# A change to a kernel

A Trainium2 kernel in raw Bass. Each change is traced through the code before it is run; then its result is given, and at the end why.

## The inputs

From the reference program:

~~~python
kernel_name = 'mk_gps_d2_gnn_r16_a771d1'
~~~

The reference program's inputs, by name, type and shape:

~~~text
x: float32 [625, 1024]
src: int32 [20000]
dst: int32 [20000]
edge_type_8: int32 [20000]
L0_gnn_weight: float32 [8, 1024, 1024]
L0_gnn_root: float32 [1024, 1024]
L0_gnn_bias: float32 [1024]
L0_gnn_w_gate: float32 [2048, 1024]
L0_gnn_b_gate: float32 [1024]
L0_mix_Wq: float32 [1024, 1024]
L0_mix_bq: float32 [1024]
L0_mix_Wk: float32 [1024, 1024]
L0_mix_bk: float32 [1024]
L0_mix_Wv: float32 [1024, 1024]
L0_mix_bv: float32 [1024]
L0_mix_Wo: float32 [1024, 1024]
L0_mix_bo: float32 [1024]
L0_ffn_q_nw: float32 [255, 1024]
L0_ffn_q_nb: float32 [255]
L0_ffn_q_w1: float32 [256, 1024, 16]
L0_ffn_q_b1: float32 [256, 16]
L0_ffn_q_w2: float32 [256, 16, 1024]
L0_ffn_q_b2: float32 [256, 1024]
L0_ffn_k_nw: float32 [255, 1024]
L0_ffn_k_nb: float32 [255]
L0_ffn_k_w1: float32 [256, 1024, 16]
L0_ffn_k_b1: float32 [256, 16]
L0_ffn_k_w2: float32 [256, 16, 1024]
L0_ffn_k_b2: float32 [256, 1024]
L0_ffn_v_nw: float32 [255, 1024]
L0_ffn_v_nb: float32 [255]
L0_ffn_v_w1: float32 [256, 1024, 16]
L0_ffn_v_b1: float32 [256, 16]
L0_ffn_v_w2: float32 [256, 16, 1024]
L0_ffn_v_b2: float32 [256, 1024]
L0_ffn_f_nw: float32 [255, 1024]
L0_ffn_f_nb: float32 [255]
L0_ffn_f_w1: float32 [256, 1024, 16]
L0_ffn_f_b1: float32 [256, 16]
L0_ffn_f_w2: float32 [256, 16, 1024]
L0_ffn_f_b2: float32 [256, 1024]
L1_gnn_W: float32 [1024, 1024]
L1_gnn_b: float32 [1024]
L1_mix_Wq: float32 [1024, 1024]
L1_mix_bq: float32 [1024]
L1_mix_Wk: float32 [1024, 1024]
L1_mix_bk: float32 [1024]
L1_mix_Wv: float32 [1024, 1024]
L1_mix_bv: float32 [1024]
L1_mix_Wo: float32 [1024, 1024]
L1_mix_bo: float32 [1024]
L1_ffn_index_b: int32 [128]
L1_ffn_index_t: int32 [128]
L1_ffn_sw1: float32 [512, 1024]
L1_ffn_sb1: float32 [512]
L1_ffn_sw2: float32 [512, 1024]
L1_ffn_sb2: float32 [512]
L1_ffn_sw3: float32 [1024, 512]
L1_ffn_sb3: float32 [1024]
L1_ffn_s_ln_g: float32 [512]
L1_ffn_s_ln_b: float32 [512]
L1_ffn_sg_w: float32 [1, 1024]
L1_ffn_sg_b: float32 [1]
L1_ffn_eg_w: float32 [8, 1024]
L1_ffn_eg_b: float32 [8]
L1_ffn_exp_bias: float32 [8]
L1_ffn_ew1: float32 [8, 512, 1024]
L1_ffn_eb1: float32 [8, 512]
L1_ffn_ew2: float32 [8, 512, 1024]
L1_ffn_eb2: float32 [8, 512]
L1_ffn_ew3: float32 [8, 1024, 512]
L1_ffn_eb3: float32 [8, 1024]
L1_ffn_sel_ln_g: float32 [512]
L1_ffn_sel_ln_b: float32 [512]
~~~

## The kernel

This version passes the check below. Parts that the changes do not touch are left out, as marked.

~~~python
from contextlib import ExitStack
import concourse.bass as bass
from concourse import mybir
F32 = mybir.dt.float32
F32R = mybir.dt.float32r
F16 = mybir.dt.float16
I32 = mybir.dt.int32
U32 = mybir.dt.uint32
ALU = mybir.AluOpType
ACT = mybir.ActivationFunctionType
AX = mybir.AxisListType
N = 625
NT = 5
TP = 628
TH = 314
D = 1024
KD = 8
NE = 20000
EJ = 160
# ... lines 20 to 22 left out
ROWS = [128, 128, 128, 128, 113]
# ... lines 24 to 31 left out
class Lane:
    def __init__(self, sem, soft=False):
        self.sem, self.n, self.steps, self.passed, self.soft = sem, 0, [], {}, soft
    def wait(self, *tickets):
        for sem, v in flat(tickets):
            k = id(sem)
            if self.passed.get(k, 0) < v:
                self.passed[k] = v
                self.steps.append(lambda e, s=sem, v=v: e.wait_ge(s, v))
    def do(self, fn, *tickets):
        self.wait(*tickets)
        self.n += 1
        self.steps.append(lambda e: fn(e).then_inc(self.sem, 1))
        return (self.sem, self.n)
# ... lines 46 to 49 left out
        before, sem, ticket = slot.next(self)
# ... lines 51 to 54 left out
        before, sem, ticket = slot.next(self)
# ... lines 56 to 75 left out
class Chain:
    def __init__(self, sem, dsem, flag, ready, lanes, entry):
        self.sem, self.dsem, self.flag, self.ready, self.lanes, self.entry = sem, dsem, flag, ready, lanes, entry
# ... lines 79 to 85 left out
    def queue(self):
        for lane in self.lanes:
            lane.wait(self.ready)
            lane.steps.append(lambda e, lane=lane: self.run(e, lane))
    def run(self, e, lane):
        v = self.value[id(lane)] = e.value_load(self.flag, min_val=0, max_val=1)
        with e.If(v > 0):
            for sem, n in flat(self.entry):
                e.wait_ge(sem, n)
            base = dmas = 0
# ... lines 96 to 104 left out
            e.wait_ge(self.sem, base)
        e.end_ifs()
    def steps(self, e, lane, steps, base, dmas, i):
        d = 0
        for k, (l, fn, is_dma) in enumerate(steps):
            d += is_dma
            if l is lane:
                e.wait_ge(self.sem, base + k)
# ... lines 113 to 125 left out
class Carve:
    def __init__(self, mem, start, end):
        self.mem, self.at, self.end = mem, start, end
    def both(self, words):
        at = slice(self.at, self.at + words)
        self.at += words
        assert self.at <= self.end
        return self.mem.f[:, at], self.mem.r[:, at]
    def __call__(self, words, dt=F32):
        f, r = self.both(words)
        return r if dt is F32R else f if dt is F32 else f.bitcast(dt)
# ... lines 137 to 145 left out
        before = (c.sem, c.n) if c.n else None
# ... lines 147 to 153 left out
        self.sem, self.size, self.have, self.at = sem, size, {False: [], True: []}, {False: 0, True: 0}
# ... lines 155 to 162 left out
def tt(L, out, a, b, op, *w):
    return L.do(lambda e: e.tensor_tensor(out, a, b, op), *w)
def ts(L, out, a, s1, op0, *w, s2=None, op1=None):
    if op1 is None:
        return L.do(lambda e: e.tensor_scalar(out, a, s1, None, op0=op0), *w)
    return L.do(lambda e: e.tensor_scalar(out, a, s1, s2, op0=op0, op1=op1), *w)
def stt(L, out, a, s, b, op0, op1, *w):
    return L.do(lambda e: e.scalar_tensor_tensor(out, a, s, b, op0=op0, op1=op1), *w)
def cpy(L, out, a, *w):
    return L.do(lambda e: e.tensor_copy(out, a), *w)
def acopy(L, out, a, *w):
    return L.do(lambda e: e.copy(out, a), *w)
def act(L, out, a, f, *w, bias=0.0, scale=1.0, accum=None):
    return L.do(lambda e: e.activation(out, a, f, bias=bias, scale=scale, accum_out=accum), *w)
def red(L, out, a, op, *w):
    return L.do(lambda e: e.tensor_reduce(out, a, axis=AX.X, op=op), *w)
def recip(L, out, a, *w):
    return L.do(lambda e: e.reciprocal(out, a), *w)
def mset(L, out, v, *w):
    return L.do(lambda e: e.memset(out, v), *w)
def mm(L, out, lhsT, rhs, start, stop, report=False):
    fn = lambda e: e.matmul(out, lhsT, rhs, start=start, stop=stop)
    if report:
        return L.do(fn)
    L.quiet(fn)
def tr(L, out, in_, ident, report=False):
# ... lines 189 to 192 left out
class Kernel:
    def __init__(self, nc, ctx, I, out, upto):
        self.nc, self.ctx, self.I, self.out, self.upto = nc, ctx, I, out, upto
        sem = lambda n: ctx.enter_context(nc.semaphore(n))
        self.V, self.A, self.T, self.P, self.S = [Lane(sem("count_" + n), n == "gpsimd") for n in
                                                  ("vector", "scalar", "tensor", "gpsimd", "sync")]
        self.sem = sem
# ... lines 200 to 206 left out
        self.Y = sb("Y", 10240)
        self.G = sb("G", 14336)
        self.C = sb("C", 2200)
        self.ps = ctx.enter_context(nc.psum_tensor("ps", [128, 8, 512], F32))
        self.cpos = 0
        self.bank = [None] * 8
# ... lines 213 to 216 left out
        self.due, self.turn, self.share = [], 0, 0
# ... lines 218 to 221 left out
    def const(self, words, dt=F32):
        c = Carve(self.C, self.cpos, 2200)
        a = c(words, dt)
        self.cpos = c.at
        return a
# ... lines 227 to 242 left out
    def split(self):
        s, d = self.inload.pop(0)
        hi = self.ring.r[:, s * 4096:s * 4096 + 2048]
        raw = self.ring[:, s * 4096 + 2048:(s + 1) * 4096]
        lo = self.ring.r[:, s * 4096 + 2048:(s + 1) * 4096]
        a = acopy(self.A, hi, raw, d)
        n = 2048 - self.share
        v = [tt(self.V, lo[:, :n], raw[:, :n], hi[:, :n], ALU.subtract, a)]
        if self.share:
            v.append(tt(self.P, lo[:, n:], raw[:, n:], hi[:, n:], ALU.subtract, a))
        self.inring.append((hi, lo, v, s))
    def prep(self, n):
        while self.load():
            pass
        while self.inload and len(self.inring) < n:
            self.split()
    def pop(self, ahead=2):
        self.prep(1 + ahead)
        return self.inring.pop(0)
# ... lines 262 to 268 stand in the diff
        self.iota = self.const(320, F16)
        self.iotap = self.const(1)
# ... lines 271 to 299 stand in the diff
        self.ready = ts(P, self.valid, self.tok1, float(N), ALU.is_le, w, pads)
    def stats(self, x, M, st, mv, *w):
        V = self.V
        V.wait(*w)
        a = V.do(lambda e: e.bn_stats(st[:M, 0:6], x[:M, 0:512]))
        b = V.do(lambda e: e.bn_stats(st[:M, 6:12], x[:M, 512:1024]))
        return V.do(lambda e: e.bn_aggr(mv[:M, 0:2], st[:M, 0:12].rearrange("p (a b) -> p a b", a=2)), b)
    def newton(self, r, v, eps, tmp, *w):
        V = self.V
        a = stt(V, tmp, v, eps, r, ALU.add, ALU.mult, *w)
        a = stt(V, tmp, tmp, -0.5, r, ALU.mult, ALU.mult, a)
# ... lines 311 to 333 stand in the diff
            T.wait(self.bank[b])
            for k in range(4):
                pe = tr(T, self.ps[:, b, k * 128:k * 128 + M], src[:M, (4 * q + k) * 128:(4 * q + k + 1) * 128],
                        self.ident[:M, :M], report=k == 3)
            p = self.ps[:, b, :].rearrange("p (b c) -> p b c", c=128)[:, :, :M]
            c = (slice(None), slice(4 * q, 4 * q + 4), slice(t * 128, t * 128 + M))
            a = acopy(self.A, hi[c], p, pe)
            v = tt(self.V, lo[c], p, hi[c], ALU.subtract, a)
            self.bank[b] = v
            out += [a, v]
        return out
    def defer(self, n, fn):
        self.due.append([n, fn])
    def tick(self):
        for d in self.due:
            d[0] -= 1
        while self.due and self.due[0][0] <= 0:
            self.due.pop(0)[1]()
    def product(self, h, groups, stat, evac, banks, *w, after=None, piece=None, need=None):
        T = self.T
        def unit(g, t, chunk):
            hi, lo, v, s = chunk
# ... lines 356 to 364 left out
            for kk in range(4):
                xh, xl = stat(g * 4 + kk)
                xh, xl = xh[:, t * 128:t * 128 + M], xl[:, t * 128:t * 128 + M]
# ... lines 368 to 396 left out
    def joint(self, units):
        chunks = {}
        for t in range(NT):
            for i, unit in enumerate(units):
                for g in range(2):
                    if t == 0:
                        chunks[i, g] = self.pop(0)
# ... lines 404 to 406 left out
        self.prep(2)
    def bcast(self, dst, src, slot, *w):
        return self.S.dma(slot, dst, src.partition_broadcast(128), *w)
    def xk(self, base):
        hi = base.r[:, 0:KD * TP].rearrange("p (k t) -> p k t", k=KD)
        lo = base.r[:, KD * TP:2 * KD * TP].rearrange("p (k t) -> p k t", k=KD)
        return hi, lo
    def input_tiles(self, XN, S0, st, mvs):
        V, A, P, S, G = self.V, self.A, self.P, self.S, self.G
        xh, xl = self.xk(self.X)
        x = [self.Y[:, 5160 + t * D:5160 + (t + 1) * D] for t in range(4)] + [G[:, 0:D]]
        xn = [G[:, (1 + t) * D:(2 + t) * D] for t in range(NT)]
# ... lines 419 to 437 stand in the diff
        xh, xl = self.xk(self.X)
        Yh = Y.r[:, 0:2560].rearrange("p (t c) -> p t c", t=NT)
        Yl = Y.r[:, 2560:5120].rearrange("p (t c) -> p t c", t=NT)
        u = Y[:, 5120:10240].rearrange("p (t c) -> p t c", t=NT)
        m = Carve(G, 0, 13312)
        cb = [m(NT * TP, F32R).rearrange("p (s c) -> p s c", s=NT) for _ in range(2)]
        Aa = m(NT * TP).rearrange("p (s c) -> p s c", s=NT)
        cs = m(640)
        m = Carve(G, m.at, 13312)
        stg = [m(TP, F32R) for _ in range(4)]
        bc = G[:, 13312:14336]
        sb = self.slot()
        stat = lambda k: (xh[:, k, :], xl[:, k, :])
        bw = self.bcast(bc, I["gb"], sb, mixdone)
        uw = [[None] * 2 for _ in range(NT)]
        def evroot(h, t, p, pe):
            M = ROWS[t]
            c = slice(h * 512, (h + 1) * 512)
            uw[t][h] = tt(V, u[:M, t, c], p, bc[:M, c], ALU.add, pe, bw, mixdone)
            return uw[t][h]
        many = self.many_edges([(L.sem, L.n) for L in self.lanes if L.n] + [self.stores[-8:]])
        build = self.build_C(cb, Carve(G, 10060, 13312), mixdone)
        for h in range(2):
            self.gemm(h, 2, stat, evroot, [0, 1, 2, 3, 4])
            next(build)
        z = mset(P, cs[:, TP:640], 0.0, mixdone)
# ... lines 464 to 489 left out
        def count_C(r):
            nonlocal csr
            T.wait(csw[r], self.bank[7])
            for t in range(NT):
                pe = mm(T, self.ps[:, 7, 2 * t:2 * t + 2], cs[:, t * 128:(t + 1) * 128], self.one2, True, True,
                        report=t == NT - 1)
# ... lines 496 to 604 left out
        V, A, P, T = self.V, self.A, self.P, self.T
# ... lines 606 to 637 left out
        V, T = self.V, self.T
# ... lines 639 to 667 left out
    def route(self, dec, dw, R, keep, m, *w):
        V, T = self.V, self.T
# ... lines 670 to 701 left out
        self.bank[7] = [b, topw, manyw]
# ... lines 703 to 726 left out
        self.bank[7] = [iw, b]
        L = Ls.rearrange("p (g l) -> p g l", g=16)
        Lw = tt(V, L, self.iota[:, 1:17].unsqueeze(1).to_broadcast([128, 16, 16]),
                lc.unsqueeze(2).to_broadcast([128, 16, 16]), ALU.is_equal, b)
        R.update(many=many, manyw=manyw, idx=idx.bitcast(U32), iw=iw, L=L, Lw=Lw, leaf=leafi.bitcast(U32), liw=liw,
                 leafi=leafi, top=top, topw=topw)
        yield
    def leaves(self, trees, rows, rowsw, m, mh, mb, gelu, free, piece):
        V, A, P, T, S = self.V, self.A, self.P, self.T, self.S
# ... lines 736 to 747 left out
        xw, tw, hw, pw, bw, many = {}, {}, {}, {}, {}, {}
        last = {}
        rd = last.get
        def biases(k):
            f, lo, hi = b1[k % 2]
# ... lines 753 to 762 left out
        def trans(i):
# ... lines 764 to 766 left out
            T.wait(self.bank[0], self.bank[1], xw[i])
# ... lines 768 to 773 left out
            for b, e in ((0, w[3]), (1, pe)):
                p = self.ps[:, b, :].rearrange("p (k n) -> p k n", k=4)
                ks = slice(4 * b, 4 * b + 4)
# ... lines 777 to 781 left out
        def first(i):
            j, k, g = i % 2, i // 16, i % 16
            R = trees[k][1]
# ... lines 785 to 787 left out
            T.wait(v, tw[i], bw[k], self.bank[2])
            sel = self.id16[:16, g:g + 1].to_broadcast([16, 128])
# ... lines 790 to 812 left out
        def flip(i):
            j = i % 2
            T.wait(self.bank[3], hw[i])
            for s in range(2):
                pe = tr(T, self.ps[:, 3, s * 128:(s + 1) * 128], hx[j][:, s * 128:(s + 1) * 128], self.ident,
                        report=s == 1)
            last["hx", j] = pe
            h, l = ht[j]
            p = self.ps[:, 3, 0:256].rearrange("p (s n) -> p s n", s=2)
            a = acopy(A, h, p, pe, rd(("ht", j)), free)
            self.bank[3] = pw[i] = tt(V, l, p, h, ALU.subtract, a)
# ... lines 824 to 861 left out
    def many_tokens(self, trees, rows, gelu, *w):
        V, A, P, T = self.V, self.A, self.P, self.T
        name = trees[0][0]
        top, flag, ready = trees[0][1]["top"], self.const(1, I32), [R["topw"] for _, R, _, _ in trees]
        for _, R, _, _ in trees[1:]:
            ready = tt(V, top, top, R["top"], ALU.max, ready)
        ready = ts(V, flag, top, 128.0, ALU.is_gt, ready)
# ... lines 869 to 874 left out
        st = m(1024)
# ... lines 876 to 878 left out
        I = self.I
        ps = self.ps
        ch = Chain(self.sem("many_" + name), self.sem("many_dma_" + name), flag[0:1, 0:1], ready, self.lanes, w)
        ch.part()
        for t in range(NT):
            M = ROWS[t]
            ch.dma(A, lambda e, i, t=t, M=M: e.dma_start(st[:M, :], rows[t * 128:t * 128 + M, :]))
            def flip(e, i, M=M):
                for k in range(KD):
                    r = e.transpose(ps[:, k // 4, (k % 4) * 128:(k % 4) * 128 + M], st[:M, k * 128:(k + 1) * 128],
                                    self.ident[:M, :M])
                return r
# ... lines 891 to 893 left out
        for name, R, out, _ in trees:
            self.many_in_tree(ch, name, R, out, gelu, xT, w1, w2, b1, tmp, hx, acc, hT, mask, leaf, cur)
        ch.queue()
    def many_in_tree(self, ch, name, R, out, gelu, xT, w1, w2, b1, tmp, hx, acc, hT, mask, leaf, cur):
        V, A, T, I, ps = self.V, self.A, self.T, self.I, self.ps
# ... lines 899 to 909 left out
        for t in range(NT):
# ... lines 911 to 917 left out
            def flip(e, i, M=M):
                for s in range(2):
                    r = e.transpose(ps[:, 1, s * 128:s * 128 + M], hx[:M, s * 128:(s + 1) * 128], self.ident[:M, :M])
                return r
# ... lines 922 to 946 left out
        V = self.V
# ... lines 948 to 963 left out
    def prep_rows(self, tree, hi, lo, stg, free, done):
        P, S, T = self.P, self.S, self.T
        name, R, src, srcw = tree
        a, b = stg
        ready = None
        for t in range(NT + 1):
# ... lines 970 to 972 left out
            if t < NT:
# ... lines 974 to 977 left out
                ready = tt(P, a[:M, :], a[:M, :], b[:M, :], ALU.add, d, g)
            yield
    def attention(self, v, kw, qw, XF, xfw, YD, yt, free, unit):
        V, A, P, T, S = self.V, self.A, self.P, self.T, self.S
        X, Y, G = self.X, self.Y, self.G
        qh, ql = self.xk(Y)
        kh, kl = self.xk(G)
        name, R, src, srcw = v
# ... lines 986 to 1008 left out
        def scores(t):
# ... lines 1010 to 1013 left out
            for k in range(KD):
# ... lines 1015 to 1019 left out
                for th in range(2):
                    r = slice(th * TH, th * TH + TH)
                    pe = mm(T, self.ps[:M, b0 + th, 0:TH], ql[:, k, c], kh[:, k, r], False, k == KD - 1,
                            report=k == KD - 1 and th == 1)
# ... lines 1024 to 1039 left out
        def flip(t):
            M = ROWS[t]
            c = slice(t * 128, t * 128 + M)
            T.wait(self.bank[6], self.bank[7], pw[t])
            for j in range(NT):
                pe = tr(T, self.ps[:ROWS[j], 6 + j // 4, (j % 4) * 128:(j % 4) * 128 + M],
                        Pm[t % 3][:M, j * 128:j * 128 + ROWS[j]], self.ident[:M, :M], report=j >= 3)
            pfree[t % 3] = pe
            p = self.ps[:, 6, :].rearrange("p (j c) -> p j c", j=4)[:, :, :M]
            p4 = self.ps[:113, 7, 0:M]
            a = acopy(A, qh[:, 0:4, c], p, pe, dead[t])
            b = acopy(A, qh[:113, 4, c], p4)
            d = tt(V, ql[:, 0:4, c], p, qh[:, 0:4, c], ALU.subtract, a)
            e = tt(V, ql[:113, 4, c], p4, qh[:113, 4, c], ALU.subtract, b)
            self.bank[6] = self.bank[7] = [a, b, d, e]
            ptw[t] = [a, b, d, e]
        yw, self.ydw = [None] * NT, []
        yfree = [None] * 3
        def values(t):
# ... lines 1059 to 1076 left out
            st = self.store(A, self.slot(), YD[r0, :], yn[i][:M, :], a)
# ... lines 1078 to 1101 left out
    def gnn1(self, xready, x2, S2, aw, free, after):
        V, A, P, T, S, I = self.V, self.A, self.P, self.T, self.S, self.I
        G, Y = self.G, self.Y
        xh, xl = self.xk(self.X)
        at = [G.r[:, i * 3140:(i + 1) * 3140].rearrange("p (s c) -> p s c", s=NT) for i in range(2)]
        hh = [Y.r[:, i * 2560:(i + 1) * 2560].rearrange("p (t c) -> p t c", t=NT) for i in range(2)]
        bc = G[:, 6280:7304]
        tmp = [G[:, 7304:7816], G[:, 7816:8328]]
        bw = self.bcast(bc, I["g1b"], self.slot(), free)
# ... lines 1111 to 1116 left out
        def evh(h, t, p, pe):
# ... lines 1118 to 1123 left out
            b = act(A, hh[0][:M, t, :], x, ACT.Copy, a, self.dinvw, read, (T.sem, T.n), scale=dv[:M, t:t + 1])
# ... lines 1125 to 1152 left out
        V, A = self.V, self.A
# ... lines 1154 to 1162 left out
    def moe_index(self, m, *w):
        V, P, T, S, I = self.V, self.P, self.T, self.S, self.I
        ii, f = self.const(2, I32), self.const(8)
        eq, lt = m(128), m(128)
        gi, si = self.const(1, I32), self.const(1, I32)
        sl = [self.slot() for _ in range(2)]
        d = [S.dma(sl[0], ii[:, 0:1], I["ib"], *w), S.dma(sl[1], ii[:, 1:2], I["it"], *w)]
        q = lambda i: f[:, i:i + 1]
        a = cpy(V, f[:, 0:2], ii, d, (V.sem, V.n))
        b = ts(V, q(2), q(0), 0.0, ALU.is_lt, a)
        b = tt(V, q(0), q(0), q(2), ALU.add, b)
        b = ts(V, q(2), q(0), 0.0, ALU.is_equal, b)
        c = ts(V, q(3), q(1), 0.0, ALU.is_lt, b)
        c = stt(V, q(1), q(3), float(N), q(1), ALU.mult, ALU.add, c)
        d = ts(V, q(3), q(1), 0.0, ALU.is_ge, c)
        d = tt(V, q(2), q(2), q(3), ALU.mult, d)
        d = ts(V, q(3), q(1), float(N) - 1, ALU.is_le, d)
        d = tt(V, q(2), q(2), q(3), ALU.mult, d)
        e = ts(V, q(4), q(1), 0.0, ALU.max, d, s2=float(N) - 1, op1=ALU.min)
        g = cpy(V, gi, q(4), e)
        g6 = ts(V, q(6), q(2), -100000.0, ALU.mult, g, s2=100000.0, op1=ALU.add)
        g7 = tt(V, q(7), q(6), q(1), ALU.add, g6)
        yield
        T.wait(g7, self.bank[7])
        pe = tr(T, self.ps[:, 7, 0:128], q(7).to_broadcast([128, 128]), self.ident, report=True)
        h = ts(V, eq, self.ps[:, 7, 0:128], q(1), ALU.is_equal, pe)
        self.bank[7] = h
        k = ts(V, lt, self.iota[:, 0:128], self.iotap, ALU.is_lt, h)
        k = tt(V, eq, eq, lt, ALU.mult, k)
        k = red(V, q(5), eq, ALU.max, k)
        k = ts(V, q(5), q(5), 100000.0, ALU.mult, k)
        k = tt(V, q(5), q(5), q(4), ALU.add, k)
        k = tt(V, si, q(5), q(6), ALU.add, k)
        self.moe = gi.bitcast(U32), g, si.bitcast(U32), k
        yield
    def ffn1(self, x3, xw, X3, x3d, XN3, xn3d, out, free):
        V, A, P, T, S, I = self.V, self.A, self.P, self.T, self.S, self.I
        xh, xl = self.xk(self.X)
# ... lines 1201 to 1208 left out
        sc, oh = m(10), m(8)
        ti = m(1, I32)
        f = m(8)
        mv, st = m(8), m(12)
        m2 = Carve(self.G, 5120, 14336)
        hi, lo = [m2(D, F32R).rearrange("p (k n) -> p k n", k=KD) for _ in range(2)]
        bs1, bs2, bg, bb = m2(512), m2(512), m2(512), m2(512)
# ... lines 1216 to 1219 left out
        bw = {}
# ... lines 1221 to 1229 left out
        sel = {}
        def gates():
            a = acopy(A, gw[2], gw[0], gwd)
            b = tt(V, gw[1], gw[0], gw[2], ALU.subtract, a)
            T.wait(b, sel["xm"], self.bank[7])
# ... lines 1235 to 1268 left out
        def ev2(h, t, p, pe):
# ... lines 1270 to 1275 left out
            def flip():
                T.wait(c, self.bank[7])
                for k in range(4):
                    pe = tr(T, self.ps[:, 7, k * 128:k * 128 + M], x[:, k * 128:(k + 1) * 128], self.ident[:M, :M],
                            report=k == 3)
                sfree[i] = pe
                pp = self.ps[:, 7, :].rearrange("p (k n) -> p k n", k=4)[:, :, :M]
                cs = slice(t * 128, t * 128 + M)
                d = acopy(A, sth[:, :, cs], pp, pe, free)
                self.bank[7] = tt(V, stl[:, :, cs], pp, sth[:, :, cs], ALU.subtract, d)
                shw[t] = self.bank[7]
# ... lines 1287 to 1329 left out
        def after(g, t):
            if (g, t) == (1, 2):
                sel["xm"] = self.split_T(osel, 128, 0, hi, lo, gxm)
                sel["xmread"] = (T.sem, T.n)
# ... lines 1334 to 1356 left out
        def flip():
            T.wait(zw, self.bank[7])
            for k in range(4):
                pe = tr(T, self.ps[:, 7, k * 128:(k + 1) * 128], h1[:, k * 128:(k + 1) * 128], self.ident,
                        report=k == 3)
            pp = self.ps[:, 7, :].rearrange("p (k n) -> p k n", k=4)
            d = acopy(A, zt[0], pp, pe)
            sel["z"] = self.bank[7] = tt(V, zt[1], pp, zt[0], ALU.subtract, d)
# ... lines 1365 to 1377 left out
        for e in range(8):
# ... lines 1379 to 1384 left out
            for c in range(2):
                bk = 2 * (e % 3) + c
                wh, wl, v, s = self.pop()
                T.wait(v, sel["z"], self.bank[bk])
                for k in range(4):
# ... lines 1390 to 1392 left out
                    pe = mm(T, self.ps[:, bk, :], zt[1][:, k, :], wh[:, n], False, k == 3, report=k == 3)
# ... lines 1394 to 1397 left out
                else:
                    ow[c] = stt(V, acc, self.ps[:, bk, :], oh[:, e:e + 1], acc, ALU.mult, ALU.add, pe, ow[c],
# ... lines 1400 to 1402 left out
    def load_edges(self, *w):
        S, I = self.S, self.I
        m = Carve(self.G, 6400, 8192)
        e = [m(EJ, I32) for _ in range(3)]
        sl = [self.slot() for _ in range(3)]
# ... lines 1408 to 1414 stand in the diff
    def rank_edges(self):
        V, P, T, S = self.V, self.P, self.T, self.S
        G = self.G
        src, dst, typ = self.edges
        word, addr, b5 = self.word, self.addr, self.b5
        O = G[:, 0:3200].bitcast(F16)
        L = G[:, 3200:6400].bitcast(F16)
        m = Carve(G, 6880, 8192)
        sh, bi = m(EJ, I32), m(EJ, I32)
        bf = m(EJ // 2, F16)
# ... lines 1425 to 1427 left out
        self.SORT = self.dram("SORT", [128 * NCH, 1], I32)
        fill = self.G[:, 3200:3400].bitcast(I32)
        f = mset(P, fill, 1023 * 128, self.ready, self.rfreeY)
# ... lines 1431 to 1433 left out
        b = ts(V, sh, src, 127, ALU.bitwise_and)
        c = tt(V, word, word, sh, ALU.bitwise_or, a, b)
        a = ts(V, bi, src, 7, ALU.logical_shift_right)
        b = stt(V, bi, bi, 8.0, typ, ALU.mult, ALU.add, a)
        c = cpy(V, bf, bi, b)
# ... lines 1439 to 1447 stand in the diff
        for i in range(1, 10):
            a = tt(V, L4[:, :, i, :], L4[:, :, i - 1, :], O4[:, :, i - 1, :], ALU.add, a, o)
            if i % 3 == 0:
                yield
# ... lines 1452 to 1454 left out
        a = cpy(V, T16, T32, a)
        T.wait(a, self.bank[7])
        mm(T, self.ps[:, 7, 0:40], self.tri, T16, True, True)
        pe = mm(T, self.ps[:, 7, 64:104], self.ones16, T16, True, True, report=True)
        m = Carve(self.Y, 5160, 10240)
        P2 = m(640).rearrange("p (J b) -> p J b", b=40)
        R = m(1600)
        rank, ri, r7 = m(EJ), m(EJ, I32), m(EJ, I32)
        a = cpy(V, P2[:, 0, :], self.ps[:, 7, 0:40], pe, self.rfreeY)
        z = red(V, self.most, self.ps[:, 7, 64:104], ALU.max)
        self.bank[7] = [a, z]
# ... lines 1466 to 1493 left out
        self.scattered = [x.ticket() for x in sl]
        self.ranked = [d, o, a]
        yield
    def build_C(self, cb, m, *free):
        V, A, P, T = self.V, self.A, self.P, self.T
# ... lines 1499 to 1502 left out
        do = [m(TP // 2, F16) for _ in range(6)]
# ... lines 1504 to 1513 left out
        def hots(k):
            r, s = k // NT, k % NT
            hot[k] = []
            for c in range(5):
                i = (5 * k + c) % 6
                col = (s * 8 + r) * 5 + c
# ... lines 1520 to 1537 left out
    def many_edges(self, *w):
        V, A, P, T = self.V, self.A, self.P, self.T
        m = Carve(self.G, 0, 8192)
        wi, bt = m(EJ, I32), m(EJ, I32)
        ws, wd, bf, me = m(EJ), m(EJ), m(EJ), m(EJ)
        cur = m(1)
        so, do = m(64, F16), m(TP // 2, F16)
# ... lines 1545 to 1565 left out
        for j in range(EC):
            def hot(e, i, j=j):
                e.tensor_scalar(so, self.iota[:, 0:128], ws[:, j:j + 1], me[:, j:j + 1], op0=ALU.is_equal, op1=ALU.mult)
                return e.tensor_scalar(do, self.iota[:, 0:TP], wd[:, j:j + 1], None, op0=ALU.is_equal)
            def mul(e, i, j=j):
                e.matmul(self.ps[:, 5, 0:TH], so, do[:, 0:TH], start=j == 0, stop=j == EC - 1)
                return e.matmul(self.ps[:, 6, 0:TH], so, do[:, TH:TP], start=j == 0, stop=j == EC - 1)
            ch.step(V, hot)
            ch.step(T, mul)
        ch.step(A, lambda e, i: e.copy(ct.rearrange("p (a b) -> p a b", a=2), self.ps[:, 5:7, 0:TH]))
# ... lines 1576 to 1580 left out
    def pads(self, base, *w):
        v = base.r[:, 0:2 * KD * TP].rearrange("p (a b) -> p a b", b=TP)[:, :, N:TP]
        return cpy(self.P, v, self.zero.unsqueeze(2).to_broadcast([128, 2 * KD, TP - N]), *w)
    def mix(self, name, sin, sinw, sout, layer, xready, yfree, mfree, piece, keepx=None, post=None, feed=None):
        nc, V, A, T, S = self.nc, self.V, self.A, self.T, self.S
        I = self.I
# ... lines 1587 to 1595 stand in the diff
        tmp = [tm[:, 0:512], tm[:, 512:1024]]
        bc, bcr = m.both(1024)
        bqc = m(8)
        tq = m(TP).rearrange("p (a b) -> p a b", a=2)
        Kt = Y[:, 0:2560].rearrange("p (t c) -> p t c", t=5)
        Vt = Y[:, 2560:2560 + 2600].rearrange("p (t j c) -> p t j c", t=5, j=4)
# ... lines 1602 to 1608 stand in the diff
        kread = None
        bfree = mfree
        nt = 0
        for h in range(2):
            kw, vw = [None] * 5, [None] * 5
            bk = self.bcast(bc[:, 0:512], I[name + "bk"][0:1, h * 512:(h + 1) * 512], sl, bfree)
            def evk(h, t, p, pe):
# ... lines 1616 to 1618 left out
                x = tt(V, a, p, bc[:M, 0:512], ALU.add, pe, bk, tfree)
                y = ts(V, b, a, 0.0, ALU.min, x)
                z = act(A, b, b, ACT.Exp, y)
                kw[t] = stt(V, Kt[:M, t, :], a, 0.0, b, ALU.max, ALU.add, z, kread, yfree)
                tfree[0] = tfree[1] = kw[t]
                return x
            stat = lambda k: (xh[:, k, :], xl[:, k, :])
# ... lines 1626 to 1629 left out
            def evv(h, t, p, pe):
# ... lines 1631 to 1634 left out
                vw[t] = tt(V, Vt[:M, t, :, 0:128], p.rearrange("p (j c) -> p j c", j=4),
                           bc[:M, 512:1024].rearrange("p (j c) -> p j c", j=4), ALU.add, pe, bv, z2, kread)
# ... lines 1637 to 1643 left out
            for jj in range(4):
                j = h * 4 + jj
                bb = 5 + jj % 3
                T.wait(kw, vw, self.bank[bb])
                for t in range(NT):
                    M = ROWS[t]
                    pe = mm(T, self.ps[:, bb, 0:130], Kt[:M, t, jj * 128:(jj + 1) * 128], Vt[:M, t, jj, :],
                            t == 0, t == NT - 1, report=t == NT - 1)
                last = None
# ... lines 1653 to 1669 stand in the diff
        nw = [None, None]
        rfree = [tfree[0], bfree]
        ofw = [[None, None] for _ in range(8)]
        ow = [[None, None] for _ in range(8)]
        def attend(j, th):
# ... lines 1675 to 1709 stand in the diff
                b0 = 2 * i
                for k in range(KD):
                    if k == 4 and j:
                        attend(j - 1, 0)
                    if k == 6 and j:
                        attend(j - 1, 1)
                        piece()
                    if k in (1, 5) and 6 <= j < 8:
                        scale((j - 6) * 2 + k // 5, 0)
                    if k in (3, 7) and 6 <= j < 8:
                        scale((j - 6) * 2 + k // 7, 1)
                    T.wait(v, xready, self.bank[b0], self.bank[b0 + 1])
                    wh = hi[:, k * 256 + jj * 128:k * 256 + jj * 128 + 128]
                    wl = lo[:, k * 256 + jj * 128:k * 256 + jj * 128 + 128]
                    for th in range(2):
                        sl_ = slice(th * TH, (th + 1) * TH)
                        o = self.ps[:, b0 + th, 0:TH]
                        mm(T, o, wh, xh[:, k, sl_], k == 0, False)
                        mm(T, o, wh, xl[:, k, sl_], False, False)
                    for th in range(2):
                        sl_ = slice(th * TH, (th + 1) * TH)
                        pe = mm(T, self.ps[:, b0 + th, 0:TH], wl, xh[:, k, sl_], False, k == KD - 1,
                                report=k == KD - 1 and th == 1)
                p = self.ps[:, b0:b0 + 2, 0:TH]
                a = ts(V, tq, p, bqc[:, j:j + 1], ALU.add, pe, tq0, tqfree, s2=0.0, op1=ALU.min)
                r = act(A, qt[i], p, ACT.Relu, a, qfree[i], bias=bqc[:, j:j + 1])
                e = act(A, tq, tq, ACT.Exp, a)
# ... lines 1737 to 1742 stand in the diff
        def tail(g, t):
# ... lines 1744 to 1752 stand in the diff
        sbuf = [q.rearrange("p a b -> p (a b)")[:, 0:512] for q in (qt[0], tq)]
        sfree = [qfree[0], tqfree]
        ofree = [None, None]
        bo = self.bcast(bc2, I[name + "bo"], sl)
        n = 0
# ... lines 1758 to 1780 left out
def program(nc, ins, out, upto=99):
    ctx = ExitStack()
    with ctx:
        K = Kernel(nc, ctx, ins, out, upto)
        I = ins
# ... lines 1786 to 1814 left out
        V, A, T, P, S = K.V, K.A, K.T, K.P, K.S
        K.consts()
        XN = K.dram("XN", [N, D])
        S0 = K.dram("S0", [N, D])
# ... lines 1819 to 1838 stand in the diff
                next(rk[0])
        xw = K.xw
        sw = K.mix("m0", S0, K.s0w, S1, 0, xw, [K.ready], [K.ready], lambda: next(rk[0], None), feed=feed)
        for _ in rk[0]:
            pass
        mixdone = [sw, (T.sem, T.n), (V.sem, V.n), (A.sem, A.n)]
# ... lines 1845 to 1851 stand in the diff
            a = K.ffn_norm(x1, xf, M, sts[:, 12 * (t % 2):12 * (t % 2) + 12], mv8[:, 8 * t:8 * t + 8], w)
            xfd.append(K.store(A, K.slot(), XF[t * 128:t * 128 + M, :], xf[:M, :], a))
            def flip():
                xfw[t] = K.split_T(xf, M, t, xh, xl, a, K.xdead)
            K.defer(4, flip)
        K.gnn0(xw, S1, sw, XN, mixdone, post)
        now = lambda: [(L.sem, L.n) for L in (V, A, T, P)]
        gated = now()
        K.share = 512
        mt, mk = Carve(K.G, 0, 10048), Carve(K.G, 10048, 14336)
        R = {n: {} for n in "qkvf"}
        dec = {n: K.decide("f" + n, xh, xl, xfw, mt, gated) for n in "qkv"}
# ... lines 1864 to 1875 left out
        prep = {}
# ... lines 1877 to 1938 left out
        nw = [None] * NT
# ... lines 1940 to 1943 left out
        def flip(t):
            x2t[t] = K.split_T(xn2[t], ROWS[t], t, xh, xl, nw[t], free) + [zx]
# ... lines 1946 to 1955 left out
        mfree = free
# ... lines 1957 to 1960 left out
        xfr = [mfree, mfree]
        def post(t, w):
# ... lines 1963 to 1966 left out
            xn = K.G[:, 5120 + i * D:6144 + i * D]
            a = K.norm(x3[t], xn, M, sts[:, 12 * i:12 * i + 12], mv8[:, 8 * t:8 * t + 8], w, xfr[i])
            x3d.append(K.store(P, K.slot(), X3[t * 128:t * 128 + M, :], x3[t][:M, :], w))
            st = K.store(P, xs[i], XN3[t * 128:t * 128 + M, :], xn[:M, :], a)
            xn3d.append(st)
            def flip():
# ... lines 1973 to 1979 stand in the diff
        S.wait(K.stores)
        with nc.Block() as block:
            block.sync(S.run)
            block.vector(V.run)
# ... lines 1984 to 1986 left out
def layout(i):
# ... lines 1988 to 1994 left out
    def edges(e, pad):
        return np.concatenate([e, np.full(128 * EJ - NE, pad, e.dtype)]).reshape(EJ, 128).T
# ... lines 1997 to 2050 left out
~~~

## The check

Each version is built for the chip and then run in the instruction-level simulator with its race detector on. The run must end, and the outputs must be finite and agree with the reference within bounds. A version can fail by a data race, a semaphore race, a deadlock, NaN or inf, wrong values, a read of memory that it has not written, or a refusal by the build. The simulator fills memory that was never written with NaN and refuses most reads of bytes that still belong to an earlier tile.

## Change 1, to the kernel above

~~~diff
--- before.py
+++ after.py
@@ -262,7 +262,7 @@
     def consts(self):
         V, P = self.V, self.P
         m = Carve(self.G, 6880, 8192)
-        it, row, col, s0 = m(128, I32), m(640, I32), m(1, I32), m(512, I32)[:8, :]
+        it, row, col, s0 = m(128, I32), m(640, I32), m(1, I32), self.Y[:16, 0:1024].bitcast(I32)
         self.ident = self.const(128)
         self.tri = self.const(64, F16)
         self.ones16 = self.const(64, F16)
@@ -271,29 +271,27 @@
         self.eps = self.const(1)
         self.eps0 = self.const(1)
         self.zero = self.const(1)
-        self.ones = self.const(2)
         self.one2 = self.const(2)
-        self.sel = self.const(512, F32R)
+        self.sel = self.const(1024, F32R)
         self.id16 = self.const(16, F32R)
         self.valid = self.const(5)
         self.tok1 = self.const(5)
+        mset(P, self.eps, 1e-5)
         p = P.do(lambda e: e.iota(it, [[1, 128]], base=0, channel_multiplier=-1))
+        self.identw = ts(P, self.ident, it, 0.0, ALU.is_equal, p)
         q = P.do(lambda e: e.iota(row, [[1, 640]], base=0, channel_multiplier=0))
         r = P.do(lambda e: e.iota(col, [[1, 1]], base=0, channel_multiplier=1))
-        ts(P, self.ident, it, 0.0, ALU.is_equal, p)
-        ts(P, self.tri, it, 0.0, ALU.is_gt)
+        ts(P, self.tri, it, 0.0, ALU.is_gt, p)
         cpy(P, self.iota, row, q)
         cpy(P, self.iotap, col, r)
         mset(P, self.ones16, 1.0)
-        mset(P, self.eps, 1e-5)
         mset(P, self.eps0, 1e-30)
-        mset(P, self.ones, 1.0)
         mset(P, self.one2, 1.0)
         self.inv = self.const(40).rearrange("p (r t) -> p r t", r=8)
         self.deg = self.const(20).rearrange("p (a t) -> p a t", a=4)
         pads = self.pads(self.X, mset(P, self.zero, 0.0))
-        s1 = P.do(lambda e: e.iota(s0, [[2, 4], [1, 2], [0, 64]], base=0, channel_multiplier=-1), (P.sem, P.n))
-        ts(P, self.sel[:8, :], s0, 0.0, ALU.is_equal, s1)
+        s1 = P.do(lambda e: e.iota(s0, [[8, 2], [1, 8], [0, 64]], base=0, channel_multiplier=-1), (P.sem, P.n))
+        ts(P, self.sel[:16, :], s0, 0.0, ALU.is_equal, s1)
         ts(P, self.id16[:16, :], it[:16, 0:16], 0.0, ALU.is_equal)
         for t in range(NT):
             w = ts(P, self.tok1[:, t:t + 1], self.iotap, 128.0 * t + 1, ALU.add, r)
@@ -311,23 +309,21 @@
         return stt(V, r, tmp, 1.5, r, ALU.add, ALU.mult, a)
     def root(self, mv, M, w):
         return act(self.A, mv[:M, 2:3], mv[:M, 1:2], ACT.Sqrt, w, bias=self.eps[:M, :])
+    def norm_scale(self, mv, w):
+        V = self.V
+        q = [mv[:, i] for i in range(4)]
+        a = recip(V, q[3], q[2], w)
+        a = self.newton(q[3], q[1], 1e-5, q[2], a)
+        return stt(V, q[2], q[0], -1.0, q[3], ALU.mult, ALU.mult, a)
+    def norm_apply(self, x, out, M, mv, w):
+        return act(self.A, out[:M, :], x[:M, :], ACT.Identity, w, bias=mv[:M, 2:3], scale=mv[:M, 3:4])
     def norm(self, x, out, M, st, mv, *w):
-        V = self.V
-        q = lambda i: mv[:M, i:i + 1]
         a = self.root(mv, M, self.stats(x, M, st, mv, *w))
-        a = recip(V, q(3), q(2), a)
-        a = self.newton(q(3), q(1), 1e-5, q(2), a)
-        a = stt(V, q(2), q(0), -1.0, q(3), ALU.mult, ALU.mult, a)
-        return act(self.A, out[:M, :], x[:M, :], ACT.Identity, a, bias=q(2), scale=q(3))
-    def scale_rows(self, x, out, M, mv, w):
-        V = self.V
-        c = recip(V, mv[:M, 3:4], mv[:M, 2:3], w)
-        c = self.newton(mv[:M, 3:4], mv[:M, 1:2], 1e-5, mv[:M, 2:3], c)
-        return ts(V, out[:M, :], x[:M, :], mv[:M, 0:1], ALU.subtract, c, s2=mv[:M, 3:4], op1=ALU.mult)
+        return self.norm_apply(x, out, M, mv, self.norm_scale(mv[:M, 0:4].rearrange("p (f t) -> p f t", t=1), a))
     def split_T(self, src, M, t, hi, lo, *w, banks=(5, 6, 7)):
         T = self.T
         out = []
-        T.wait(self.ready, *w)
+        T.wait(self.identw, *w)
         for q in range(2):
             b = banks[self.turn % len(banks)]
             self.turn += 1
@@ -419,19 +415,46 @@
         ld, nw, self.xw, self.s0w, self.xnw = [], [None] * NT, [None] * NT, [], []
         for t in range(NT):
             ld.append(S.dma(self.slot(), x[t][:ROWS[t], :], self.I["x"][t * 128:t * 128 + ROWS[t], :]))
-            if t < 4:
+            if t in (1, 2):
                 self.load()
-        def norm(t):
+        mv = [mvs[:, 4 * t:4 * t + 4] for t in range(NT)]
+        all_ = mvs.rearrange("p (t f) -> p f t", f=4)
+        z = mset(V, mvs, 1.0)
+        rt, sc = {}, {}
+        def stats(t):
+            s = self.stats(x[t], ROWS[t], st[:, 12 * (t % 2):12 * (t % 2) + 12], mv[t], ld[t], z)
+            rt[t] = act(A, mv[t][:ROWS[t], 2:3], mv[t][:ROWS[t], 1:2], ACT.Sqrt, s, self.identw,
+                        bias=self.eps[:ROWS[t], :])
+        def scale(*ts_):
+            a = self.norm_scale(all_[:, :, ts_[0]:ts_[-1] + 1], [rt[t] for t in ts_])
+            for t in ts_:
+                nw[t] = self.norm_apply(x[t], xn[t], ROWS[t], mv[t], a)
+        def flip(t):
+            self.xw[t] = self.split_T(xn[t], ROWS[t], t, xh, xl, nw[t])
+        def put(t):
             M = ROWS[t]
             r = slice(t * 128, t * 128 + M)
-            nw[t] = self.norm(x[t], xn[t], M, st[:, 12 * (t % 2):12 * (t % 2) + 12], mvs[:, 4 * t:4 * t + 4], ld[t],
-                              self.ready)
             self.xnw.append(self.store(A, self.slot(), XN[r, :], xn[t][:M, :], nw[t]))
             a = tt(P, x[t][:M, :], x[t][:M, :], xn[t][:M, :], ALU.add, nw[t])
             self.s0w.append(self.store(P, self.slot(), S0[r, :], x[t][:M, :], a))
-        def flip(t):
-            self.xw[t] = self.split_T(xn[t], ROWS[t], t, xh, xl, nw[t])
-        return norm, flip
+        stats(0)
+        scale(0)
+        stats(1)
+        flip(0)
+        self.share = 1024
+        self.prep(1)
+        scale(1)
+        stats(2)
+        flip(1)
+        self.prep(2)
+        stats(3)
+        scale(2, 3)
+        self.prep(3)
+        stats(4)
+        scale(4)
+        self.prep(4)
+        self.share = 0
+        return flip, put
     def gnn0(self, xready, S1, S1w, XN, mixdone, post):
         V, A, P, T, S, I = self.V, self.A, self.P, self.T, self.S, self.I
         Y, G = self.Y, self.G
@@ -1408,7 +1431,7 @@
         self.edges = e
         self.edgew = [S.dma(sl[i], e[i], I[n], *w) for i, n in enumerate(("src", "dst", "typ"))]
         self.word = self.const(EJ, I32)
-        self.addr = self.const(EJ, I32)
+        self.addr = self.Y[:, 10048:10048 + EJ].bitcast(I32)
         self.b5 = self.const(EJ, I32)
         self.most = self.const(1)
         self.flagC = self.const(1, I32)
@@ -1439,9 +1462,11 @@
         d = ts(V, b5, bi, 5.0, ALU.mult)
         yield
         O3 = O.rearrange("p (j b) -> p j b", b=40)
-        o = tt(V, O3, bf.unsqueeze(2).to_broadcast([128, EJ, 40]),
-               self.iota[:, 0:40].unsqueeze(1).to_broadcast([128, EJ, 40]), ALU.is_equal, c, self.ready, self.rfreeY)
-        yield
+        for j in range(0, EJ, 32):
+            o = tt(V, O3[:, j:j + 32, :], bf[:, j:j + 32].unsqueeze(2).to_broadcast([128, 32, 40]),
+                   self.iota[:, 0:40].unsqueeze(1).to_broadcast([128, 32, 40]), ALU.is_equal, c, self.ready,
+                   self.rfreeY)
+            yield
         O4 = O.rearrange("p (J i b) -> p J i b", i=10, b=40)
         L4 = L.rearrange("p (J i b) -> p J i b", i=10, b=40)
         a = mset(V, L4[:, :, 0, :], 0.0, fw)
@@ -1587,9 +1612,9 @@
         piece = piece or (lambda: None)
         xh, xl = self.xk(self.X)
         Y, G = self.Y, self.G
-        m = Carve(G, 8192, 14336)
+        m = Carve(G, 8128, 14336)
         kvb = m(1024).rearrange("p (j c) -> p j c", j=8)
-        ks8 = m(64).rearrange("p (j c) -> p j c", j=8)
+        ks = m(192).rearrange("p (j c) -> p j c", j=8)
         bc2 = m(1024)
         qt = [m(TP).rearrange("p (a b) -> p a b", a=2) for i in range(2)]
         tm, tmr = m.both(1024)
@@ -1602,7 +1627,7 @@
         sl = self.slot()
         slq = self.slot()
         tq0 = S.dma(slq, bqc, I[name + "bq"], mfree)
-        z1 = mset(V, G[:, 8192:8192 + 1088], 0.0, mfree, (V.sem, V.n), (A.sem, A.n))
+        z1 = mset(self.P, G[:, 8128:8128 + 1216], 0.0, mfree, (V.sem, V.n), (A.sem, A.n))
         z2 = None
         kvt = [None] * 8
         tfree = [mfree, mfree]
@@ -1653,17 +1678,15 @@
                 for q in range(2):
                     r = slice(q * 64, q * 64 + 64)
                     a = cpy(V, kvb[r, j, r], self.ps[r, bb, r], pe, z1)
-                    c = (j % 4) * 2 + q
-                    b = cpy(V, ks8[r, j, c:c + 1], self.ps[r, bb, 128:129], z1)
+                    c = 8 + (j % 4) * 2 + q
+                    b = cpy(V, ks[r, j, c:c + 1], self.ps[r, bb, 128:129], z1)
                 self.bank[bb] = b
                 kvt[j] = b
                 piece()
             kread = pe
         oh, ol = self.xk(self.Y)
         of = self.Y[:, KD * TP:2 * KD * TP].rearrange("p (k t) -> p k t", k=KD)
-        rn = bc[:8, 0:TP].rearrange("p (a b) -> p a b", a=2)
-        rnh = tmr[:8, 0:TP].rearrange("p (a b) -> p a b", a=2)
-        rnl = bcr[:8, 0:TP].rearrange("p (a b) -> p a b", a=2)
+        rn, rnh, rnl = bc[:16, 0:TH], tmr[:16, 0:TH], bcr[:16, 0:TH]
         qw = [None, None]
         qfree = [None, None]
         tqfree = None
@@ -1675,35 +1698,36 @@
             i, g, jj = j % 2, j // 4, j % 4
             q = qt[i][:, th, :]
             T.wait(qw[i], kvt[j], self.bank[6])
-            if jj == 0:
-                T.wait(self.bank[4 + th])
-            pn = mm(T, self.ps[:8, 4 + th, 0:TH], ks8[:, j, :], q, jj == 0, jj == 3, report=True)
+            if jj == 0 and th == 0:
+                T.wait(self.bank[4])
+            pn = mm(T, self.ps[:16, 4, 0:TH], ks[:, j, 8 - 8 * th:24 - 8 * th], q, jj == 0 and th == 0,
+                    jj == 3 and th == 1, report=True)
             pe = mm(T, self.ps[:, 6, 0:TH], kvb[:, j, :], q, True, True, report=True)
             ofw[j][th] = self.bank[6] = acopy(A, of[:, j, th * TH:(th + 1) * TH], self.ps[:, 6, 0:TH], pe, kread)
             if th == 1:
                 qfree[i] = pe
             if jj == 3 and th == 1:
-                p = self.ps[:8, 4:6, 0:TH]
-                a = ts(V, rn, p, 1e-6, ALU.max if layer == 0 else ALU.add, pn, rfree)
-                self.bank[4] = self.bank[5] = a
+                a = ts(V, rn, self.ps[:16, 4, 0:TH], 1e-6, ALU.max if layer == 0 else ALU.add, pn, rfree)
+                self.bank[4] = a
                 b = recip(V, rn, rn, a)
                 c = acopy(A, rnh, rn, b)
                 nw[g] = tt(V, rnl, rn, rnh, ALU.subtract, c)
         def scale(j, th):
             g, jj = j // 4, j % 4
-            sel = self.sel[:8, jj * 128:(jj + 1) * 128]
+            sel = self.sel[:16, th * 512 + jj * 128:th * 512 + (jj + 1) * 128]
             o = of[:, j, th * TH:(th + 1) * TH]
             b = 7 if g == 0 else 5 + (2 * j + th) % 3
             T.wait(nw[g], self.bank[b])
-            mm(T, self.ps[:, b, 0:TH], sel, rnh[:, th, :], True, False)
-            pe = mm(T, self.ps[:, b, 0:TH], sel, rnl[:, th, :], False, True, report=True)
+            mm(T, self.ps[:, b, 0:TH], sel, rnh, True, False)
+            pe = mm(T, self.ps[:, b, 0:TH], sel, rnl, False, True, report=True)
             rfree[0] = pe
             a = tt(V, o, o, self.ps[:, b, 0:TH], ALU.mult, pe, ofw[j][th])
             self.bank[b] = a
             b = acopy(A, oh[:, j, th * TH:(th + 1) * TH], o, a)
             ow[j][th] = tt(V, ol[:, j, th * TH:(th + 1) * TH], o, oh[:, j, th * TH:(th + 1) * TH], ALU.subtract, b)
+        T.wait(self.ready)
         for c4 in range(4):
-            hi, lo, v, s = self.pop()
+            hi, lo, v, s = self.pop(0)
             for jj in range(2):
                 j = c4 * 2 + jj
                 i = j % 2
@@ -1737,6 +1761,7 @@
                 qw[i] = tt(V, qt[i], qt[i], tq, ALU.add, r, e)
                 tqfree = qw[i]
                 self.bank[b0] = self.bank[b0 + 1] = [a, r]
+                self.prep(1 + jj)
                 piece()
             self.wfree[s] = pe
         self.xkdone = (T.sem, T.n)
@@ -1744,9 +1769,9 @@
             if g == 0 and t == 0:
                 attend(7, 0)
                 attend(7, 1)
-            if g == 0 and t >= 3:
-                for i in range(4):
-                    scale(2 * t - 2 + i // 2, i % 2)
+            if g == 0 and t:
+                for i in ((0, 1, 2), (3, 4, 5), (6, 7), ())[t - 1]:
+                    scale(4 + i // 2, i % 2)
         sw = []
         sls = [self.slot() for _ in range(2)]
         slo = [self.slot() for _ in range(2)]
@@ -1819,20 +1844,18 @@
         S1 = K.dram("S1", [N, D])
         xh, xl = K.xk(K.X)
         sts = K.const(24)
-        mvs = K.const(20)
-        norm, flip = K.input_tiles(XN, S0, sts, mvs)
+        mv8 = K.const(40)
+        flip, put = K.input_tiles(XN, S0, sts, mv8[:, 0:20])
         K.load_edges()
-        norm(0)
-        K.prep(1)
-        norm(1)
-        flip(0)
         rk = []
         def feed(k, t):
-            if k == 1 and t < 3:
-                norm(t + 2)
-            if k == 2 and t < 4:
-                flip(t + 1)
+            if k == 2 and t < 3:
+                flip(t + 2)
+            if k == 3 and t < 3:
+                put(t)
             if k == 0 and t == 4:
+                put(3)
+                put(4)
                 K.rfreeY = [K.xnw, K.s0w, (T.sem, T.n)]
                 rk.append(K.rank_edges())
             if t == 4:
@@ -1845,7 +1868,6 @@
         X1, XF, YD = [K.dram(n, [N, D]) for n in ("X1", "XF", "YD")]
         Q = {n: K.dram("F" + n, [N, D]) for n in "qkvf"}
         x1d, xfd, xfw = [], [], [None] * NT
-        mv8 = K.const(40)
         def post(t, x1, xf, w):
             M = ROWS[t]
             x1d.append(K.store(A, K.slot(), X1[t * 128:t * 128 + M, :], x1[:M, :], w))
@@ -1973,7 +1995,7 @@
                 x3t[t] = K.split_T(xn, M, t, xh, xl, a, K.xkdone) + [K.zx]
                 xfr[i] = [st, (T.sem, T.n)]
             K.defer(3, flip)
-        mi = K.moe_index(Carve(K.G, 7304, 8192), mfree)
+        mi = K.moe_index(Carve(K.G, 7304, 8128), mfree)
         x3w = K.mix("m1", SX, gd, None, 1, x2t, gd, mfree, lambda: next(mi, None), keepx=x3, post=post)
         free = now()
         K.ffn1(x3, x3t, X3, x3d, XN3, xn3d, out, free)
~~~

### Trace

1. The hunks in order.
- `consts`: `s0` moves to `Y[:16, 0:1024]`; `sel` grows to 1024 words; `ones` goes; `eps` and `ident` come first and `identw` is new.
- `norm` splits into `norm_scale` and `norm_apply`; `scale_rows` goes; `split_T` waits on `identw`.
- `input_tiles` computes all five norms up front, flips tiles 0 and 1, and splits weights with `share` 1024.
- `addr` moves to `Y[:, 10048:10208]`; the one-hot `O` is built in five chunks with five yields.
- `mix`: carve from 8128, `ks` of 192 words, `z1` on gpsimd, normaliser in bank 4 only, `pop(0)` with a `prep` per j, `scale` spread over t=1..3.
- `program`: `mv8` moves up; `feed` changes; the `moe_index` carve ends at 8128.

2. Space in C (2200 words). Visible constants: ident 128, tri 64, ones16 64, iota 320, iotap 1, eps/eps0/zero 3, one2 2, sel 1024, id16 16, valid and tok1 10, inv and deg 60, sts 24, mv8 40, word 160, b5 160, most and flagC 2. The total is 2078. `moe_index` adds 2+8+1+1 = 12, and each `many_tokens` call 1. About 110 words remain for unprinted ones. The mix carve is 1024+192+1024+1256+1024+1024+8+628 = 6180; 8128+6180 = 14308, below 14336.

3. Does the earlier `identw` leave anything unready? On gpsimd the `eps` memset is count 1, the `it` iota 2, `ident` 3. A wait for 3 covers `ident`, and `eps` for the Sqrt bias. `split_T` no longer waits for the pads, but it writes only columns below 625, while pads are 625..627. The K and V products read columns t*128 to t*128+M, ending at 625. The Q products read halves of 314 up to 628, and `T.wait(self.ready)` stands before that loop. Closed.

4. `s0` in Y. The iota writes 16 partitions by 2*8*64 = 1024 words; `sel` reads it after `s1`. Kt is the next writer of Y[0:2560] and waits `yfree`, which is `[K.ready]`. That is the last gpsimd count of `consts`, so it covers the read.

5. Selector and `ks`. `s0` holds 8*th + c - p, so column th*512+c*64.. is one at partition 8*th+c. `ks` is nonzero at column 8+2*jj+q. For th=0 the slice is 8..23, giving row 2*jj+q; for th=1 it is 0..15, giving row 8+2*jj+q. `scale` takes columns th*512+jj*128, which are c=2jj and 2jj+1. First, middle (jj=2, th=1, rows 12 and 13) and last (rows 14 and 15) agree.

6. Does the single bank 4 group lose sums? `start` holds only at jj=0, th=0, and all eight matmuls write the same 16 rows and 314 columns. The Trainium skill's PSUM page says the first matmul clears written bits over its bank and quadrants and later ones add; the other half adds zeros. `self.bank[4] = a` guards the next group, and the output product needs that ticket for bank 4.

7. `z1` on gpsimd covers 8128+1216 = 9344, exactly kvb and ks. Both copies wait `z1`, and T waits `kvt[j]`. The constants' scratch now ends at 6880+769 = 7649, so words 8128..8191 are free there. The printed part of the rank scratch ends at 7280. `moe_index` uses 7304..7560.

8. Norms. `mset(V, mvs, 1.0)` fills all 20 columns on 128 partitions, so `norm_scale` on rows 113..127 of tile 4 reads ones, not unwritten words. `stats` waits `z`, `scale(2, 3)` waits rt[2] and rt[3]; each Newton step waits its predecessor, and `norm_apply` waits the last. `norm` gives `[M,4,1]`, whose `mv[:, i]` is `[M,1]`, legal. The later `mv8` writes in `post` come long after these reads, behind vector steps that wait scalar tickets.

9. `feed`. `joint` runs t outside and two units by two groups inside, so k is 0..3 per t. Tiles 0 and 1 are flipped up front; at k=2, t=0,1,2 flip tiles 2,3,4, each before its use. `put(0..2)` run at k=3 of t=0..2 and `put(3)`, `put(4)` at t=4, k=0, immediately before `rfreeY` is formed, so it holds all ten stores.

10. Ring. Is a slot reloaded while its popped chunk is still being read, since `self.prep(1 + jj)` now runs before `self.wfree[s] = pe`? The body of `load` is left out. `joint` in the passing code pops four chunks with `pop(0)`, each calling `load` while earlier popped chunks have no release yet, so that state is already exercised. In the Q loop only one chunk is held.

11. Rank pacing. Four more yields are added. Visible nexts before the first `of` write: 4 in `feed`, 8 in the jj loops, 1 after j=0, making 13. Visible yields up to the table sums: 1+5+3 = 9. The tenth reaches `P2` in Y 5160.., under `of` (5024..10048). Three nexts remain for the unprinted stage, where seven or so stood before. Whether `P2`, `R` and `rank` finish by then depends on left-out lines. Vector order plus the `qw` wait cover whatever was queued earlier.

12. `addr` at 10048 lies just past `of` (ends 10048) and past the x tiles (end 9256). gnn0's `u` spans 5120..10240, and tile 4, h=1 writes 9728..10240, over `addr`. Does that write follow the scatters? `mixdone` lacks their tickets. `next(build)` is queued after h=0, and `build_C` must consume the sorted table, so its vector steps before h=1 plausibly follow the scatter; its waits are left out. The position of `addr` lets it outlive `of`.

13. `scale` in `tail`: t=1 gives (4,0),(4,1),(5,0), t=2 gives (5,1),(6,0),(6,1), t=3 gives (7,0),(7,1). All eight precede group 1. `nw[1]` is set by `attend(7, 1)` at t=0, and `rfree[0]` carries the earlier readers.

14. Chunked `O`: 160/32 = 5 chunks cover it, and the last ticket `o` counts all. Callers of `scale_rows` or `ones` are not printed, so nothing shows one left.

15. Weighing: no printed line shows a fault. The riskiest new access is `u` over `addr`, closed as far as seen by the build steps queued ahead of h=1; the rank pacing is second. The forecast is a pass, with a data race in Y as the alternative.

Verdict before the run: it passes the check (chance of passing: 68 in 100).

### Result

The version failed with a data race.

~~~text
RaceCondition: Single-core race (core 0)
WRITE(Y) without proper synchronization with prior op READ(Y) that updates dma_soft_6 to 16, but this WRITE only waited on dma_soft_6 >= 0.
Prior Instruction I-10095 :  PL DMACopy out=[dt.int32@SORT_set:[[1, 25600], [1, 1]]] in=[dt.int32@C_set+1756:[[2200, 128], [1, 1]], dt.uint32@Y_set+10048:[[10240, 128], [1, 1]], R[Pool_val_25599_10093]] queue=qPoolDynamic mode=Copy oob_is_err=False cce_op=AluOpType.bypass single_packet=False ant_dge_precooked=False  update:S[dma_soft_6]+=16
Current Instruction I-2758 : DVE TensorTensor wait:S[count_tensor]>=155 out=[dt.float32@Y_set+9728:[[10240, 113], [1, 512]]] in=[dt.float32@ps_set+2048:[[4096, 113], [1, 512]], dt.float32@G_set+13824:[[14336, 113], [1, 512]]] op=AluOpType.add  update:S[count_vector]++1
~~~

## Trying a fix

Step 12 named this. The DMACopy reads `addr` at Y+10048 for SORT and raises dma_soft_6 to 16. `evroot` at t=4, h=1 writes Y+9728, 512 words, having waited only dma_soft_6 >= 0. That write needs the scatter tickets; C has only 122 words left of 2200, too few for `addr`.

~~~diff
--- before.py
+++ after.py
@@ -477,5 +477,6 @@
             M = ROWS[t]
             c = slice(h * 512, (h + 1) * 512)
-            uw[t][h] = tt(V, u[:M, t, c], p, bc[:M, c], ALU.add, pe, bw, mixdone)
+            uw[t][h] = tt(V, u[:M, t, c], p, bc[:M, c], ALU.add, pe, bw, mixdone,
+                          self.scattered if (t, h) == (NT - 1, 1) else None)
             return uw[t][h]
         many = self.many_edges([(L.sem, L.n) for L in self.lanes if L.n] + [self.stores[-8:]])
~~~

`self.scattered` is set before `gnn0` starts, because the program drains `rk[0]` first, and it holds a ticket of every slot in `sl`. Only tile 4, h=1 of `u` reaches words 10048 to 10207, so one wait covers them. The scatters were queued before `gnn0`, so no cycle is likely. The left-out lines of `many_edges` may still read `addr`, and the rank pacing in Y remains a smaller doubt. A pass is more likely than not. Chance of passing: 77 in 100.

The patched version passed the check.

The run confirms the cause: with the scatter tickets on the `evroot` write of `u` that covers `addr`, the check passes; the patched version was not run on a chip. The patch cures the fault and orders no other tile of `u`. That add, and the vector steps queued behind it, now wait until the scatters have finished. The try's 122 free words in C leave out the 12 that `moe_index` takes and the one for each `many_tokens` call; either way there are too few for the 160 of `addr`. The forecast's doubt about `many_edges` rested on left-out lines, and this run shows no fault there.

## Why change 1 failed

The deciding rule is in the Trainium skill's DMA page: of a DMA's completion semaphore, only the full count shows that the DMA has finished. A compute count in `mixdone` would show it if a counted step came after a wait on that semaphore, but the message reports that this write is ordered after no more than `dma_soft_6 >= 0`. Before the change `addr` was a constant in C, so the same write of `u` never overlapped it. A chip would be at risk too: a late scatter could take float values as offsets. How often that would happen was not measured.

The trace in hindsight. Step 12 found the exact overlap and saw that `mixdone` lacks the scatter tickets. It then assumed that `build_C` "must consume the sorted table, so its vector steps before h=1 plausibly follow the scatter". Needing the table at some time does not show that a vector wait on the scatters stands before this write.

No printed line supports that assumption. `evroot` lists its tickets in full, `self.scattered` is not among them, and nothing printed between `mixdone` and that write names it. An open overlap with no printed wait should have outweighed a guess, and step 15 should not have called this access "closed as far as seen".

Step 11's pacing worry is not a fault that the check found, since the patched version keeps that pacing and passes. Step 2's sum agrees with the message: its constants before `word` add to 1756, the offset in `C_set+1756`.

To carry over. When a DMA's offset table moves from a private constant into a shared buffer, list every later writer of those words and find the wait on that DMA's completion ticket that orders the write: among the writer's own waits, earlier on its engine, or before a step that it waits for. A compute-engine count by itself does not stand in for the ticket; it does where a counted step came after such a wait.
